# A change to a kernel

A Trainium2 kernel in raw Bass. Each change is traced through the code before it is run; then its result is given, and at the end why.

## The inputs

From the reference program:

~~~python
kernel_name = 'mk_flamingo_gated_d1_seqx_r4_f06d11'
~~~

The reference program's inputs, by name, type and shape:

~~~text
x: float32 [128, 128, 256]
ctx_768: float32 [128, 128, 192]
mask_BxS2_bf1: bool [128, 128]
g_xattn: float32 [1]
g_ffn: float32 [1]
L0_xattn_Wq: float32 [256, 256]
L0_xattn_Wk: float32 [192, 256]
L0_xattn_Wv: float32 [192, 256]
L0_xattn_Wo: float32 [256, 256]
L0_ffn_W1: float32 [1024, 256]
L0_ffn_b1: float32 [1024]
L0_ffn_W2: float32 [256, 1024]
L0_ffn_b2: float32 [256]
~~~

## The kernel

This version passes the check below. Parts that the changes do not touch are left out, as marked.

~~~python
from contextlib import ExitStack
import concourse.bass as bass
from concourse import mybir
F32 = mybir.dt.float32
F16 = mybir.dt.float16
BF16 = mybir.dt.bfloat16
I32 = mybir.dt.int32
U8 = mybir.dt.uint8
ACT = mybir.ActivationFunctionType
ALU = mybir.AluOpType
AX = mybir.AxisListType
HEADS = 16
# ... lines 13 to 16 left out
class Group:
    def __init__(self, half, parity):
        self.half, self.parity = half, parity
    def after(self, k):
        s = self.parity + k
        return Group(self.half + s // 2, s % 2)
# ... lines 23 to 25 left out
    def batch(self, b):
        return self.half * 4 + (2 * self.parity + b)
def bass_gated_cross_attention_ternary_ffn(
    nc: bass.Bass, x, ctx_in, mask, g_xattn, g_ffn, wq, wk, wv, wo, w1, b1, w2, b2, out
):
    B, S, D = x.shape
    C = ctx_in.shape[2]
    FF = w1.shape[0]
# ... lines 34 to 40 stand in the diff
    UNITS = HEADS // UH
    VC = 2 * HD + 1
    VH = HD + 1
    FB = FF // P
    QB = 4
    NQ = B // QB
    SCALE = float(HD) ** -0.5
    HR = 3 * HD
    SR = HR + 2
# ... lines 50 to 56 stand in the diff
    with ExitStack() as top:
        def sem(name):
            return top.enter_context(nc.semaphore(name))
        def sb(name, shape, dt, where=top):
            return where.enter_context(nc.sbuf_tensor(name, shape, dt))
        xres = sb("xres", [P, B, D], F32)
        ident = sb("ident", [P, P], F32)
        ident16 = sb("ident16", [P, P], F16)
        ones = sb("ones", [P, P], F32)
        gates = sb("gates", [P, 4], F32)
        stats = sb("stats", [P, QB, 6], F32)
        meanvar = sb("meanvar", [P, QB, 2], F32)
# ... lines 69 to 105 stand in the diff
        w2_raw = sb("w2_raw", [P, KD, FF], F32, two)
        w_neg = sb("w_neg", [P, FB * D], F16, two)
        w1_t = sb("w1_t", [P, FB, D], F16, two)
        w2_t = sb("w2_t", [P, KD, FF], F16, two)
        w1T = sb("w1T", [P, KD, FF], F16, two)
        w2T = sb("w2T", [P, FB, D], F16, two)
        b1_sb = sb("b1_sb", [P, FB], F32, two)
        b2_sb = sb("b2_sb", [P, D], F32, two)
        b2g = sb("b2g", [P, D], F32, two)
        yln = sb("yln", [P, QB, D], F32, two)
        y16 = [sb(f"y16_{p}", [P, 2, KD, QB * S], F16, two) for p in range(2)]
        hid = [sb(f"hid{p}", [P, QB * S], F32, two) for p in range(HBUF)]
        hidl = [sb(f"hidl{p}", [P, QB * S], F16, two) for p in range(HBUF)]
        ystage = [sb(f"ystage{p}", [P, QB, D], F32, two) for p in range(2)]
        two.close()
        bank = [top.enter_context(nc.psum_tensor(f"bank{i}", [P, 512], F32)) for i in range(8)]
        tr_bank, pj_bank = bank[0], bank[1]
# ... lines 123 to 126 left out
        weights_in = sem("weights_in")
        patterns_set = sem("patterns_set")
        mask_in = sem("mask_in")
        mask_f32 = sem("mask_f32")
        mask_transposed = sem("mask_transposed")
        mask_copied = sem("mask_copied")
        mask_counted = sem("mask_counted")
# ... lines 134 to 159 stand in the diff
        w_transposed, wT_copied = sem("w_transposed"), sem("wT_copied")
        b2_scaled = sem("b2_scaled")
        y_step, y_ready, y_done = sem("y_step"), sem("y_ready"), sem("y_done")
        y_transposed, y_high, y_split = sem("y_transposed"), sem("y_high"), sem("y_split")
        biased = sem("biased")
# ... lines 165 to 168 left out
        def move_parts(sp, g, b, parts, src, dst, moved):
            for i, part in enumerate(parts):
                sp.dma_start(dst[g.parity][i * HD:(i + 1) * HD, b], src[:, part, b]).then_inc(moved[b], 16)
        def move_heads(sp, g, b, split, free):
            if free is not None:
                sp.wait_ge(scored, free)
            sp.wait_ge(q_split, split)
            move_parts(sp, g, b, (0, 1, 0), q16[g.parity], q_rows, q_moved)
            sp.wait_ge(k_split, split)
            move_parts(sp, g, b, (0, 0, 1), k16, k_rows, k_moved)
# ... lines 179 to 183 left out
        def load_ctx(sp, g):
            sp.dma_start(ctx_sb[g.parity][:], ctx_v[:, bass.ds(g.batch(0), 2), :]).then_inc(
                ctx_loaded[g.parity], 16)
        def sp_group(sp, g, left):
            first = isinstance(g.half, int) and g.n == 0
            def held(value):
                return value if isinstance(value, int) else sp.snap(value)
            split1, split2 = held(g.n + 2), held(g.n + 3)
            scored_before = None if first else held(2 * UNITS * g.n)
            scored_b0 = held((g.n + 3) * (2 * UNITS) - 5 * UNITS)
            max_b1, max_b0 = held(g.batch(1) + 1), held(g.batch(0) + 3)
# ... lines 195 to 198 left out
            if left >= 3:
                sp.wait_ge(ctx_transposed, split1)
                load_ctx(sp, g.after(3))
            if left >= 1:
                move_heads(sp, g.after(1), 1, split1, scored_before)
            move_max(sp, g, 1, max_b1)
            if left >= 2:
                move_heads(sp, g.after(2), 0, split2, scored_b0)
            if left >= 1:
                move_max(sp, g.after(1), 0, max_b0)
        def transpose_x(pe, g, tr_free):
            for busy in tr_free:
                pe.wait_ge(*busy)
            pe.wait_ge(ln_done, 2 * (g.n + 1))
            for k in range(KD):
                for b in range(2):
# ... lines 215 to 252 stand in the diff
            n = g.batch(b) * UNITS + u
            if not (isinstance(n, int) and n < 2):
                pe.wait_ge(max_taken, n - 1)
            if u == 0:
                pe.wait_ge(k_moved[b], 16 * 3 * (g.n + 1))
                pe.wait_ge(q_moved[b], 16 * 3 * (g.n + 1))
            for c in range(UH):
                last = pe.matmul(sm_bank[u % 2][:, c * S:(c + 1) * S],
                                 q_rows[g.parity][0:HD, b, u * UH + c, :],
                                 k_rows[g.parity][0:HD, b, u * UH + c, :], start=True, stop=True)
            last.then_inc(rough_scored, 1)
        def transpose_max(pe, g, b, tr_free):
            for busy in tr_free:
                pe.wait_ge(*busy)
            n = g.batch(b)
            pe.wait_ge(max_split, n + 1)
            pe.transpose(tr_bank[0:2 * HEADS, 0:S // 2].bitcast(F16), smax16[:, b, :],
                         ident16[:]).then_inc(max_transposed, 1)
            return [(maxT_copied, n + 1)]
        def scores(pe, g, b, u):
            n = g.batch(b) * UNITS + u
            if u == 0:
                pe.wait_ge(max_moved[b], 16 * (g.n + 1))
            if not (isinstance(n, int) and n < 2):
                pe.wait_ge(exp_done, n - 1)
            for c in range(UH):
                last = pe.matmul(st_bank[u % 2][:, c * S:(c + 1) * S],
                                 k_rows[g.parity][0:SR, b, u * UH + c, :],
                                 q_rows[g.parity][0:SR, b, u * UH + c, :], start=True, stop=True)
            last.then_inc(scored, 1)
        def weigh(pe, g, b, u):
            n = g.batch(b)
# ... lines 285 to 288 left out
            if u == 0 and not (isinstance(n, int) and n < 2):
                pe.wait_ge(norm_done, n - 1)
            for c in range(UH):
                h = u * UH + c
                o = pv_bank[b][:, h * VH:(h + 1) * VH]
                high = prob[u][:].bitcast(BF16)[:, 2 * c * S + 1:2 * (c + 1) * S:2]
                low = probl[u][:, c * S:(c + 1) * S]
                vh, vl = v16[g.parity][:, b, h, 0:VH], v16[g.parity][:, b, h, VH:VC]
                pe.matmul(o, high, vh, start=(h == 0), stop=False, skip_group_check=True)
                pe.matmul(o[:, 0:HD], high, vl, start=False, stop=False, skip_group_check=True)
                pe.matmul(o, low, vh, start=False, stop=False, skip_group_check=True)
                last = pe.matmul(o[:, 0:HD], low, vl, start=False, stop=(h == HEADS - 1), skip_group_check=True)
            last.then_inc(weighed, 1)
        def transpose_attn(pe, n, b, tr_free):
            for busy in tr_free:
                pe.wait_ge(*busy)
            pe.wait_ge(norm_done, n + 1)
            for k in range(KD):
# ... lines 307 to 320 stand in the diff
            pe.wait_ge(consts_set, NC_SETS)
            pe.wait_ge(mask_f32, 1)
            pe.transpose(st_bank[0][:, 0:B], maskT, ident[:]).then_inc(mask_transposed, 1)
            pe.wait_ge(mask_copied, 1)
            pe.matmul(st_bank[1][:, 0:B], ones[:], vmask[:], start=True, stop=True).then_inc(mask_counted, 1)
# ... lines 326 to 333 stand in the diff
            pe.wait_ge(q_split, 1)
            for m in range(KD):
                project_k(pe, g0, m)
            tr = transpose_x(pe, g1, tr)
            pe.wait_ge(k_split, 1)
            for b in range(2):
                project_v(pe, g0, b)
            tr = transpose_ctx(pe, g1, tr)
            pe.wait_ge(v_split, 1)
            for m in range(KD):
                project_q(pe, g1, m)
            tr = transpose_x(pe, g0.after(2), tr)
            for u in range(2):
                rough_scores(pe, g0, 0, u)
            pe.wait_ge(q_split, 2)
            project_k(pe, g1, 0)
            for u in range(2, UNITS):
                rough_scores(pe, g0, 0, u)
            project_k(pe, g1, 1)
            transpose_max(pe, g0, 0, tr)
            for u in range(2):
                rough_scores(pe, g0, 1, u)
        def pe_group(pe, g, left):
            first = isinstance(g.half, int) and g.n == 0
            before, g1, g2 = g.after(-1), g.after(1), g.after(2)
            tr = [(maxT_copied, 1)] if first else []
# ... lines 360 to 384 left out
            if left >= 2:
                pe.wait_ge(q_split, g.n + 3)
# ... lines 387 to 394 left out
            if left >= 1:
                rough_scores(pe, g1, 0, 3)
            scores(pe, g, 1, 1)
            weigh(pe, g, 0, 3)
            if left >= 3:
                tr = transpose_x(pe, g.after(3), tr)
            if left >= 1:
                rough_scores(pe, g1, 1, 0)
            scores(pe, g, 1, 2)
            weigh(pe, g, 1, 0)
            if left >= 1:
                tr = transpose_max(pe, g1, 0, tr)
                if left >= 2:
                    pe.wait_ge(k_split, g.n + 3)
                else:
                    pe.wait_ge(v_split, g.n + 1)
                project_v(pe, g1, 0)
            if left >= 1:
                rough_scores(pe, g1, 1, 1)
            scores(pe, g, 1, 3)
            weigh(pe, g, 1, 1)
            tr = transpose_attn(pe, g.batch(0), 0, tr)
            if left >= 1:
                project_v(pe, g1, 1)
            if left == 0:
                tr = project_out(pe, g.batch(0), tr)
                for u in range(2, UNITS):
# ... lines 422 to 427 stand in the diff
                act.wait_ge(x_transposed, g.n)
            for b in range(2):
                r = 2 * g.parity + b
                act.activation(xln[:, b, :], row_of(g.batch(b)), ACT.Identity, bias=norm[:, 1, r:r + 1],
                               scale=norm[:, 0, r:r + 1]).then_inc(ln_done, 1)
        def copy_xT(act, g):
# ... lines 434 to 460 stand in the diff
                act.wait_ge(weighed, 2 * UNITS * (g.n - 1))
            act.wait_ge(masks_picked, g.n + 1)
            for b in range(2):
                last = act.activation(v16[g.parity][:, b, :, 0:HD],
                                      pj_bank[:, b * D:(b + 1) * D].rearrange("p (h d) -> p h d", h=HEADS),
                                      ACT.Identity, bias=0.0, scale=masks[g.parity][:, b:b + 1])
            last.then_inc(v_high, 1)
        def copy_maxT(act, g, b):
            n = g.batch(b)
            act.wait_ge(max_transposed, n + 1)
            if not (isinstance(g.half, int) and g.n == 0):
                act.wait_ge(max_moved[b], 16 * g.n)
            act.copy(smaxT[b][:],
                     tr_bank[0:2 * HEADS, 0:S // 2].bitcast(F16)).then_inc(maxT_copied, 1)
        def exponentials(act, g, b, u):
            n = g.batch(b) * UNITS + u
            act.wait_ge(scored, n + 1)
            if not (isinstance(n, int) and n < UNITS):
                act.wait_ge(weighed, n - (UNITS - 1))
            act.activation(prob[u][:], st_bank[u % 2][:], ACT.Exp, bias=0.0,
                           scale=masks[g.parity][:, 2 + b:3 + b]).then_inc(exp_done, 1)
        def copy_attnT(act, n):
# ... lines 483 to 495 stand in the diff
            high_k(act, g0)
            copy_xT(act, g1)
            high_v(act, g0)
            copy_ctxT(act, g1)
            apply_x(act, g0.after(2))
            high_q(act, g1)
            copy_xT(act, g0.after(2))
            copy_maxT(act, g0, 0)
            high_k(act, g1)
        def act_group(act, g, left):
            first = isinstance(g.half, int) and g.n == 0
            g1, g2, g3 = g.after(1), g.after(2), g.after(3)
            exponentials(act, g, 0, 0)
            exponentials(act, g, 0, 1)
            if left >= 2:
                copy_ctxT(act, g2)
                high_q(act, g2)
# ... lines 513 to 515 left out
            if not first:
                copy_attnT(act, g.batch(0) - 1)
            if left >= 3:
                apply_x(act, g3)
            if left >= 2:
                high_k(act, g2)
# ... lines 522 to 534 left out
        def ln_part(dve, i, rows, step, base, ready):
# ... lines 536 to 545 left out
            elif i == 2:
                dve.tensor_scalar(half, meanvar[:, :, 1], EPS, -0.5, ALU.add, ALU.mult)
                last = dve.tensor_scalar(t, meanvar[:, :, 1], EPS, None, ALU.add)
            elif i == 3:
                last = dve.tensor_scalar(y.bitcast(I32), t.bitcast(I32), -0.5, RSQRT_SEED, ALU.mult, ALU.add)
            elif i == LN_PARTS - 1:
                dve.scalar_tensor_tensor(norm[:, 1, :], meanvar[:, :, 0], -1.0, norm[:, 0, :], ALU.mult,
                                         ALU.mult).then_inc(ready, 1)
                return
            elif i % 3 == 1:
                last = dve.tensor_tensor(t, y, y, ALU.mult)
            elif i % 3 == 2:
                last = dve.tensor_tensor(t, t, half, ALU.mult)
            else:
                last = dve.scalar_tensor_tensor(norm[:, 0, :] if i == LN_PARTS - 2 else y, t, 1.5, y, ALU.add,
                                                ALU.mult)
            last.then_inc(step, 1)
        def row_of(batch):
            return xres[:, bass.ds(batch, 1), :].rearrange("p o d -> p (o d)")
        def norm_x(dve, half, parts):
            for i in parts:
                if i == 0:
                    dve.wait_ge(x_in, 16 * (half + 1))
                if i == LN_PARTS - 2 and not (isinstance(half, int) and half == 0):
# ... lines 570 to 586 stand in the diff
            for c, source in ((0, vmask), (2, escale)):
                last = pool.tensor_tensor(masks[g.parity][:, c:c + 2], source[:, bass.ds(g.batch(0), 2)],
                                          ones[:, 0:2], ALU.mult)
# ... lines 590 to 596 stand in the diff
            dve.wait_ge(v_high, g.n + 1)
            for b in range(2):
                last = dve.scalar_tensor_tensor(
                    v16[g.parity][:, b, :, VH:VC],
                    pj_bank[:, b * D:(b + 1) * D].rearrange("p (h d) -> p h d", h=HEADS),
                    masks[g.parity][:, b:b + 1], v16[g.parity][:, b, :, 0:HD], ALU.mult, ALU.subtract)
            last.then_inc(v_split, 1)
        def take_max(dve, g, b, u):
            n = g.batch(b) * UNITS + u
            dve.wait_ge(rough_scored, n + 1)
            dve.tensor_reduce(smax[:, b, u * UH:(u + 1) * UH],
                              sm_bank[u % 2][:].rearrange("p (h j) -> p h j", h=UH), AX.X,
                              ALU.max).then_inc(max_taken, 1)
        def round_max(dve, g, b):
            n = g.batch(b)
            dve.wait_ge(max_taken, (n + 1) * UNITS)
            dve.tensor_scalar(smax16[:, b, 0:HEADS], smax[:, b, :], 1.0 / MAX_UNIT, None,
                              ALU.mult).then_inc(max_rounded, 1)
        def low_max(dve, g, b):
            n = g.batch(b)
            dve.wait_ge(max_rounded, n + 1)
            dve.scalar_tensor_tensor(smax16[:, b, HEADS:2 * HEADS], smax[:, b, :], 1.0 / MAX_UNIT,
                                     smax16[:, b, 0:HEADS], ALU.mult, ALU.subtract).then_inc(max_split, 1)
        def pv_of(b):
            return pv_bank[b][:, 0:HEADS * VH].rearrange("p (h c) -> p h c", h=HEADS)
        def sum_weighed(dve, n, b):
            dve.wait_ge(weighed, (n + 1) * UNITS)
            if not (isinstance(n, int) and n < 2):
                dve.wait_ge(attn_transposed, n - 1)
            dve.reciprocal(rsum[:, b, :], pv_of(b)[:, :, HD]).then_inc(norm_read, 1)
        def normalise(dve, n, b):
            dve.wait_ge(norm_read, n + 1)
            dve.tensor_tensor(attn[b][:], pv_of(b)[:, :, 0:HD],
                              rsum[:, b, :].unsqueeze(2).to_broadcast([P, HEADS, HD]),
# ... lines 631 to 639 stand in the diff
            g0, g1 = Group(0, 0), Group(0, 1)
# ... lines 641 to 668 stand in the diff
            low_max(dve, g0, 0)
            low_k(dve, g1)
            for u in range(2):
                take_max(dve, g0, 1, u)
        def dve_group(dve, g, left):
            first = isinstance(g.half, int) and g.n == 0
            g1, g2 = g.after(1), g.after(2)
            def norm(i):
                if left == 0:
                    norm_y(dve, Group(0, 0), (i,))
# ... lines 679 to 684 stand in the diff
            norm(1)
            take_max(dve, g, 1, 3)
            round_max(dve, g, 1)
            norm(2)
            low_max(dve, g, 1)
            norm(3)
            if not first:
                sum_weighed(dve, g.batch(0) - 1, 1)
                norm(4)
                normalise(dve, g.batch(0) - 1, 1)
# ... lines 695 to 700 stand in the diff
                take_max(dve, g1, 0, 0)
            norm(6)
# ... lines 703 to 708 stand in the diff
            if left >= 2:
                low_k(dve, g2)
            norm(9)
            if not first:
                add_attention(dve, g.batch(0) - 1)
            norm(10)
            if left >= 1:
                take_max(dve, g1, 0, 3)
                round_max(dve, g1, 0)
                norm(11)
# ... lines 719 to 724 stand in the diff
            if left >= 1:
                take_max(dve, g1, 1, 0)
            norm(13)
            if left >= 1:
# ... lines 729 to 739 stand in the diff
            pool.wait_ge(exp_done, n + 1)
            pool.tensor_tensor(probl[u][:], prob[u][:], prob[u][:].bitcast(BF16)[:, 1::2],
                               ALU.subtract).then_inc(prob_split, 1)
        def pool_group(pool, g, left):
            for b in range(2):
                for u in range(UNITS):
                    low_prob(pool, g, b, u)
                    if b == 1 and u == 0 and left >= 1:
                        pick_masks(pool, g.after(1))
# ... lines 749 to 761 left out
        def sum_weights(dve, i):
            dve.wait_ge(ffn_in, 16 * 2)
            dve.tensor_reduce(wstat[:, i:i + 1], (w1_raw, w2_raw)[i][:].rearrange("p a b -> p (a b)"), AX.X,
                              ALU.add, apply_absolute_value=True).then_inc(w_step, 1)
        def thresholds(dve):
# ... lines 767 to 770 left out
            dve.tensor_scalar(wstat[:, 4:6], wstat[:, 2:4], -1.0, None, ALU.mult).then_inc(w_step, 1)
            dve.wait_ge(w_step, 4)
        def make_ternary(dve, i):
            raw, tern = ((w1_raw, w1_t), (w2_raw, w2_t))[i]
# ... lines 775 to 779 left out
            dve.scalar_tensor_tensor(tern[:].rearrange("p a b -> p (a b)"), flat, wstat[:, 2 + i:3 + i],
                                     w_neg[:], ALU.is_gt, ALU.subtract).then_inc(w_ternary, 1)
        def scale_b2(dve):
            dve.wait_ge(ffn_b2_in, 16)
            dve.tensor_scalar(b2g[:], b2_sb[:], gate_f, None, ALU.mult).then_inc(b2_scaled, 1)
        def prepare_weights_pe(pe):
            pe.wait_ge(w_step, 2)
            pe.matmul(h_bank[0][:, 0:2], ones[:], wstat[:, 0:2], start=True, stop=True).then_inc(w_summed, 1)
# ... lines 788 to 805 left out
        def prepare_weights_act(act):
            flat = [w1T[:, k, :] for k in range(KD)] + [
                w2T[:, 4 * q:4 * q + 4, :].rearrange("p f d -> p (f d)") for q in range(FB // 4)]
            for q, dst in enumerate(flat):
                act.wait_ge(w_transposed, q + 1)
                act.copy(dst, y_bank[0][q % 2][:].bitcast(F16)).then_inc(wT_copied, 1)
# ... lines 812 to 815 left out
        def norm_y(dve, g, parts):
            for i in parts:
                if i == LN_PARTS - 2:
                    if isinstance(g.half, int) and g.n == 0:
                        dve.wait_ge(ln_done, B)
                    else:
                        dve.wait_ge(y_done, QB * g.n)
                rows = [row_of(g.n * QB + b) for b in range(QB)] if i == 0 else ()
                ln_part(dve, i, rows, y_step, g.n * (LN_PARTS - 1), y_ready)
        def apply_y(act, g, batches):
            act.wait_ge(y_ready, g.n + 1)
            if not (isinstance(g.half, int) and g.n == 0):
                act.wait_ge(y_transposed, KD * g.n)
            for b in batches:
                act.activation(yln[:, b, :], row_of(g.n * QB + b), ACT.Identity, bias=norm[:, 1, b:b + 1],
                               scale=norm[:, 0, b:b + 1]).then_inc(y_done, 1)
        def transpose_y(pe, g):
            pe.wait_ge(y_done, QB * (g.n + 1))
            for k in range(KD):
                if not (isinstance(g.half, int) and g.n == 0):
                    pe.wait_ge(y_split, KD * g.n)
# ... lines 837 to 839 left out
        def high_y(act, g):
            for k in range(KD):
                act.wait_ge(y_transposed, KD * g.n + (k + 1))
                if k == 0 and not (isinstance(g.half, int) and g.n < 2):
                    act.wait_ge(h_made, FB * (g.n - 1))
                act.copy(y16[g.parity][:, 0, k, :], yt_bank[k][:]).then_inc(y_high, 1)
        def low_y(dve, g):
            for k in range(KD):
                dve.wait_ge(y_high, KD * g.n + (k + 1))
                dve.tensor_tensor(y16[g.parity][:, 1, k, :], yt_bank[k][:], y16[g.parity][:, 0, k, :],
                                  ALU.subtract).then_inc(y_split, 1)
        def hidden(pe, g, f):
            n = g.n * FB + f
            if f == 0:
                pe.wait_ge(y_split, KD * (g.n + 1))
# ... lines 855 to 863 left out
        def gelu(act, g, f):
            n = g.n * FB + f
            act.wait_ge(h_made, n + 1)
            if not (isinstance(n, int) and n < HBUF):
                act.wait_ge(h_used, n - (HBUF - 1))
            act.activation(hid[f % HBUF][:], h_bank[f % 2][:], ACT.Gelu, bias=b1_sb[:, f:f + 1]).then_inc(gelu_done, 1)
        def low_h(dve, g, f):
            n = g.n * FB + f
            dve.wait_ge(gelu_done, n + 1)
            dve.tensor_tensor(hidl[f % HBUF][:], hid[f % HBUF][:], hid[f % HBUF][:].bitcast(BF16)[:, 1::2],
                              ALU.subtract).then_inc(h_split, 1)
# ... lines 875 to 886 left out
        def pe_step(pe, g, left):
            first = isinstance(g.half, int) and g.n == 0
# ... lines 889 to 902 left out
        def act_step(act, g, left):
            first = isinstance(g.half, int) and g.n == 0
# ... lines 905 to 911 left out
        def add_y(dve, g, batches):
            dve.wait_ge(h_used, FB * (g.n + 1))
# ... lines 914 to 916 left out
            for b in batches:
                o = y_bank[g.parity][b // 2][:, (b % 2) * D:(b % 2 + 1) * D]
                dve.scalar_tensor_tensor(ystage[g.parity][:, b, :], o, gate_f,
                                         xres[:, bass.ds(g.n * QB + b, 1), :].rearrange("p o d -> p (o d)"),
                                         ALU.mult, ALU.add).then_inc(y_added, 1)
        def dve_step(dve, g, left):
            first = isinstance(g.half, int) and g.n == 0
            for f in range(FB):
                low_h(dve, g, f)
                if f < 4 and left >= 1:
                    norm_y(dve, g.after(1), (range(0, 2), range(2, 6), range(6, 10), range(10, LN_PARTS))[f])
                if f in (4, 5) and not first:
                    add_y(dve, g.after(-1), range((f - 4) * QB // 2, (f - 3) * QB // 2))
                if f == FB - 2 and left >= 1:
                    low_y(dve, g.after(1))
            if left == 0:
                add_y(dve, g, range(QB))
        def pool_step(pool, g, left):
            pool.wait_ge(y_done, QB * (g.n + 1))
            rows = xres[:, bass.ds(g.n * QB, QB), :]
            pool.tensor_tensor(rows, rows, b2g[:].unsqueeze(1).to_broadcast([P, QB, D]), ALU.add).then_inc(biased, 1)
        def sp_step(sp, g, left):
            sp.wait_ge(y_added, QB * (g.n + 1))
            sp.dma_start(out_v[:, bass.ds(g.n * QB, QB), :], ystage[g.parity][:]).then_inc(y_out[g.parity], 16)
        block = top.enter_context(nc.Block())
        @block.sync
        def _(sp):
            sp.dma_start(escale[:].bitcast(U8)[:, 0:S], mask).then_inc(mask_in, 16)
# ... lines 945 to 955 stand in the diff
            sp.wait_ge(ln_ready, 1)
            load_x(sp, 1)
            sp.wait_ge(ctx_transposed, 1)
            load_ctx(sp, Group(1, 0))
            sp.wait_ge(k_rows_set, 2)
# ... lines 961 to 971 left out
            sp.wait_ge(x1_done, B)
            with nc.allow_non_contiguous_dma(reason="1024 biases, one a row"):
# ... lines 974 to 979 left out
        def _(pool):
            pool.memset(ident[:], 0.0).then_inc(consts_set, 1)
# ... lines 982 to 985 left out
            pool.tensor_copy(ident16[:], ident[:]).then_inc(consts_set, 1)
# ... lines 987 to 1004 left out
        def _(act):
            act_first(act)
            over_groups(act, act_group, 2)
            act.wait_ge(x1_done, B)
# ... lines 1009 to 1013 left out
        def _(dve):
            dve_first(dve)
            over_groups(dve, dve_group, 2)
            dve.wait_ge(x1_done, B)
# ... lines 1018 to 1044 left out
~~~

## The check

Each version is built for the chip and then run in the instruction-level simulator with its race detector on. The run must end, and the outputs must be finite and agree with the reference within bounds. A version can fail by a data race, a semaphore race, a deadlock, NaN or inf, wrong values, a read of memory that it has not written, or a refusal by the build. The simulator fills memory that was never written with NaN and refuses most reads of bytes that still belong to an earlier tile.

## Change 1, to the kernel above

~~~diff
--- before.py
+++ after.py
@@ -34,7 +34,8 @@
     P = 128
     HD = D // HEADS
     KD = D // P
-    C1 = C - P
+    CK = C // 2
+    WS = 64.0
     T = 2 * S
     NG = B // 2
     UH = 4
@@ -50,7 +51,7 @@
     MAX_UNIT = 64.0
     LAG = 2
     HBUF = 4
-    assert S == P and D == KD * P and 0 < C1 <= P and UH * S == 512 and B % 8 == 0 and FB % HBUF == 0
+    assert S == P and D == KD * P and CK <= P and C == 2 * CK and UH * S == 512 and B % 8 == 0 and FB % HBUF == 0
     x_v = x.rearrange("b s d -> s b d")
     out_v = out.rearrange("b s d -> s b d")
     ctx_v = ctx_in.rearrange("b s c -> s b c")
@@ -69,37 +70,40 @@
         rstd = sb("rstd", [P, 3, QB], F32)
         norm = sb("norm", [P, 2, QB], F32)
         wstat = sb("wstat", [P, 8], F32)
-        gate_x, gate_f = gates[:, 2:3], gates[:, 3:4]
+        gate_xw, gate_f = gates[:, 0:1], gates[:, 3:4]
         one = ExitStack()
         q_rows, k_rows = [None] * 2, [None] * 2
         for p in range(2):
             q_rows[p] = sb(f"q_rows{p}", [SR, 2, HEADS, S], F16, one)
             k_rows[p] = sb(f"k_rows{p}", [64, 2, HEADS, S], F16, one)
-        wq_sb = sb("wq_sb", [P, KD, D], F32, one)
-        wk_sb = sb("wk_sb", [P, 2, D], F32, one)
-        wv_sb = sb("wv_sb", [P, 2, D], F32, one)
-        wo_sb = sb("wo_sb", [P, KD, D], F32, one)
+        wq16 = sb("wq16", [P, 2, KD, D], F16, one)
+        wk16 = sb("wk16", [CK, 2, 2, D], F16, one)
+        wv16 = sb("wv16", [CK, 2, 2, D], F16, one)
+        wo16 = sb("wo16", [P, 2, KD, D], F16, one)
+        vone = sb("vone", [P, HEADS], F32, one)
         vmask = sb("vmask", [P, B], F32, one)
         escale = sb("escale", [P, B], F32, one)
         masks = [sb(f"masks{p}", [P, 4], F32, one) for p in range(2)]
         ctx_sb = [sb(f"ctx_sb{p}", [P, 2, C], F32, one) for p in range(2)]
         xln = sb("xln", [P, 2, D], F32, one)
-        xlnT = sb("xlnT", [P, KD, T], F32, one)
-        ctxT = [sb(f"ctxT{p}", [P, 2, T], F32, one) for p in range(2)]
+        xT16 = sb("xT16", [P, 2, KD, T], F16, one)
+        ctxT16 = [sb(f"ctxT16_{p}", [CK, 2, 2, T], F16, one) for p in range(2)]
         q16 = [sb(f"q16_{p}", [P, 2, 2, KD, S], F16, one) for p in range(2)]
         k16 = sb("k16", [P, 2, 2, KD, S], F16, one)
         v16 = [sb(f"v16_{p}", [P, 2, HEADS, VC], F16, one) for p in range(2)]
         prob = [sb(f"prob{p}", [P, UH * S], F32, one) for p in range(UNITS)]
         probl = [sb(f"probl{p}", [P, UH * S], F16, one) for p in range(UNITS)]
         wq_raw = prob[0][:].rearrange("p (k n) -> p k n", k=KD)
-        wk_raw = prob[1][:].rearrange("p (k n) -> p k n", k=2)
+        wk_raw = prob[1][0:CK].rearrange("p (k n) -> p k n", k=2)
+        wv_raw = prob[2][0:CK].rearrange("p (k n) -> p k n", k=2)
+        wo_raw = prob[3][:].rearrange("p (k n) -> p k n", k=KD)
         smax = sb("smax", [P, 2, HEADS], F32, one)
         smax16 = sb("smax16", [P, 2, 2 * HEADS], F16, one)
         smaxT = [sb(f"smaxT{p}", [2 * HEADS, S], F16, one) for p in range(2)]
         rsum = sb("rsum", [P, 2, HEADS], F32, one)
         attn = [sb(f"attn{p}", [P, HEADS, HD], F32, one) for p in range(2)]
-        attnT = sb("attnT", [P, KD, S], F32, one)
-        maskT = attnT[:, 0, :]
+        attnT16 = sb("attnT16", [P, 2, KD, S], F16, one)
+        maskT = attn[0][:].rearrange("p h d -> p (h d)")[:, 0:P]
         one.close()
         two = ExitStack()
         w1_raw = sb("w1_raw", [P, FB, D], F32, two)
@@ -134,26 +138,26 @@
         mask_set = sem("mask_set")
         masks_picked, v_masked = sem("masks_picked"), sem("v_masked")
         gates_in = sem("gates_in")
-        gates_set = sem("gates_set")
+        gates_set, gate_scaled = sem("gates_set"), sem("gate_scaled")
         x_in = sem("x_in")
         ctx_loaded = [sem(f"ctx_loaded{p}") for p in range(2)]
         ln_step = sem("ln_step")
         ln_ready, ln_done = sem("ln_ready"), sem("ln_done")
-        x_transposed, xT_copied = sem("x_transposed"), sem("xT_copied")
-        ctx_transposed, ctxT_copied = sem("ctx_transposed"), sem("ctxT_copied")
+        x_transposed, xT_high, xT_split = sem("x_transposed"), sem("xT_high"), sem("xT_split")
+        ctx_transposed, ctxT_high, ctxT_split = sem("ctx_transposed"), sem("ctxT_high"), sem("ctxT_split")
         q_made, q_high, q_split = sem("q_made"), sem("q_high"), sem("q_split")
         k_made, k_high, k_split = sem("k_made"), sem("k_high"), sem("k_split")
         v_made, v_high, v_split = sem("v_made"), sem("v_high"), sem("v_split")
         q_moved = [sem(f"q_moved{b}") for b in range(2)]
         k_moved = [sem(f"k_moved{b}") for b in range(2)]
-        weights_permuted = sem("weights_permuted")
+        weights_high, weights_split = sem("weights_high"), sem("weights_split")
         rough_scored, max_taken = sem("rough_scored"), sem("max_taken")
         max_rounded, max_split = sem("max_rounded"), sem("max_split")
         max_transposed, maxT_copied = sem("max_transposed"), sem("maxT_copied")
         max_moved = [sem(f"max_moved{b}") for b in range(2)]
         scored, exp_done, prob_split = sem("scored"), sem("exp_done"), sem("prob_split")
         weighed, norm_read, norm_done = sem("weighed"), sem("norm_read"), sem("norm_done")
-        attn_transposed, attnT_copied = sem("attn_transposed"), sem("attnT_copied")
+        attn_transposed, attnT_high, attnT_split = sem("attn_transposed"), sem("attnT_high"), sem("attnT_split")
         projected, x1_done = sem("projected"), sem("x1_done")
         ffn_in, b1_in, ffn_b2_in = sem("ffn_in"), sem("b1_in"), sem("ffn_b2_in")
         w_step, w_summed, w_ternary = sem("w_step"), sem("w_summed"), sem("w_ternary")
@@ -215,38 +219,48 @@
                     last = pe.transpose(tr_bank[:, k * T + b * S:k * T + (b + 1) * S],
                                         xln[:, b, k * P:(k + 1) * P], ident[:])
             last.then_inc(x_transposed, 1)
-            return [(xT_copied, g.n + 1)]
+            return [(xT_split, g.n + 1)]
         def transpose_ctx(pe, g, tr_free):
             for busy in tr_free:
                 pe.wait_ge(*busy)
             pe.wait_ge(ctx_loaded[g.parity], 16 * (g.half + 1))
-            for b in range(2):
-                pe.transpose(tr_bank[:, b * S:(b + 1) * S], ctx_sb[g.parity][:, b, 0:P], ident[:])
-            for b in range(2):
-                last = pe.transpose(tr_bank[0:C1, T + b * S:T + (b + 1) * S],
-                                    ctx_sb[g.parity][:, b, P:C], ident[:])
+            for k in range(2):
+                for b in range(2):
+                    last = pe.transpose(tr_bank[0:CK, k * T + b * S:k * T + (b + 1) * S],
+                                        ctx_sb[g.parity][:, b, k * CK:(k + 1) * CK], ident[:])
             last.then_inc(ctx_transposed, 1)
-            return [(ctxT_copied, g.n + 1)]
+            return [(ctxT_split, g.n + 1)]
+        SPLIT = ((0, 0), (0, 1), (1, 0))
+        def by_batch(m):
+            return pj_bank[:].rearrange("p (b m s) -> p m b s", m=KD, b=2)[:, m]
         def project_q(pe, g, m):
             if m == 0:
-                pe.wait_ge(xT_copied, g.n + 1)
+                pe.wait_ge(xT_split, g.n + 1)
             for k in range(KD):
-                last = pe.matmul(pj_bank[:, m * T:(m + 1) * T], wq_sb[:, k, m * P:(m + 1) * P],
-                                 xlnT[:, k, :], start=(k == 0), stop=(k == KD - 1))
+                for i, (wp, xp) in enumerate(SPLIT):
+                    last = pe.matmul(by_batch(m), wq16[:, wp, k, m * P:(m + 1) * P],
+                                     xT16[:, xp, k, :].rearrange("p (b s) -> p b s", b=2),
+                                     start=(k == 0 and i == 0 and m == 0), stop=(k == KD - 1 and i == 2),
+                                     skip_group_check=True)
             if m == KD - 1:
                 last.then_inc(q_made, 1)
         def project_k(pe, g, m):
             if m == 0:
-                pe.wait_ge(ctxT_copied, g.n + 1)
-            for k, rows in enumerate((P, C1)):
-                last = pe.matmul(pj_bank[:, m * T:(m + 1) * T], wk_sb[0:rows, k, m * P:(m + 1) * P],
-                                 ctxT[g.parity][0:rows, k, :], start=(k == 0), stop=(k == 1))
+                pe.wait_ge(ctxT_split, g.n + 1)
+            for k in range(2):
+                for i, (wp, xp) in enumerate(SPLIT):
+                    last = pe.matmul(by_batch(m), wk16[:, wp, k, m * P:(m + 1) * P],
+                                     ctxT16[g.parity][:, xp, k, :].rearrange("p (b s) -> p b s", b=2),
+                                     start=(k == 0 and i == 0 and m == 0), stop=(k == 1 and i == 2),
+                                     skip_group_check=True)
             if m == KD - 1:
                 last.then_inc(k_made, 1)
         def project_v(pe, g, b):
-            for k, rows in enumerate((P, C1)):
-                last = pe.matmul(pj_bank[:, b * D:(b + 1) * D], ctxT[g.parity][0:rows, k, b * S:(b + 1) * S],
-                                 wv_sb[0:rows, k, :], start=(k == 0), stop=(k == 1))
+            for k in range(2):
+                for i, (wp, xp) in enumerate(SPLIT):
+                    last = pe.matmul(pj_bank[:, b * D:(b + 1) * D], ctxT16[g.parity][:, xp, k, b * S:(b + 1) * S],
+                                     wv16[:, wp, k, :], start=(k == 0 and i == 0 and b == 0),
+                                     stop=(k == 1 and i == 2), skip_group_check=True)
             if b == 1:
                 last.then_inc(v_made, 1)
         def rough_scores(pe, g, b, u):
@@ -307,14 +321,15 @@
                 last = pe.transpose(tr_bank[:, k * S:(k + 1) * S],
                                     attn[b][:].rearrange("p h d -> p (h d)")[:, k * P:(k + 1) * P], ident[:])
             last.then_inc(attn_transposed, 1)
-            return [(attnT_copied, n + 1)]
+            return [(attnT_split, n + 1)]
         def project_out(pe, n, tr_free):
             for busy in tr_free:
                 pe.wait_ge(*busy)
-            pe.wait_ge(attnT_copied, n + 1)
+            pe.wait_ge(attnT_split, n + 1)
             for k in range(KD):
-                last = pe.matmul(tr_bank[:, 0:D], attnT[:, k, :], wo_sb[:, k, :], start=(k == 0),
-                                 stop=(k == KD - 1))
+                for i, (wp, xp) in enumerate(SPLIT):
+                    last = pe.matmul(tr_bank[:, 0:D], attnT16[:, xp, k, :], wo16[:, wp, k, :],
+                                     start=(k == 0 and i == 0), stop=(k == KD - 1 and i == 2))
             last.then_inc(projected, 1)
             return [(x1_done, n + 1)]
         def pe_first(pe):
@@ -326,8 +341,7 @@
             g0, g1 = Group(0, 0), Group(0, 1)
             pe.wait_ge(ln_done, 2)
             tr = transpose_x(pe, g0, [])
-            pe.wait_ge(weights_in, 16 * 6)
-            pe.wait_ge(weights_permuted, 4)
+            pe.wait_ge(weights_split, 4)
             for m in range(KD):
                 project_q(pe, g0, m)
             tr = transpose_ctx(pe, g0, tr)
@@ -422,6 +436,10 @@
                     weigh(pe, g, 1, u)
                 tr = transpose_attn(pe, g.batch(1), 1, tr)
                 project_out(pe, g.batch(1), tr)
+        def permuted(w, m):
+            return w[:, m * P:(m + 1) * P].rearrange("p (d j) -> p d j", d=HD)
+        def permuted_raw(raw, m):
+            return raw.rearrange("p (j m d) -> p m d j", m=KD, d=HD)[:, m]
         def apply_x(act, g):
             act.wait_ge(ln_ready, g.half + 1)
             if not (isinstance(g.half, int) and g.n == 0):
@@ -434,27 +452,26 @@
             act.wait_ge(x_transposed, g.n + 1)
             if not (isinstance(g.half, int) and g.n == 0):
                 act.wait_ge(q_made, g.n)
-            act.copy(xlnT[:].rearrange("p k t -> p (k t)"), tr_bank[:]).then_inc(xT_copied, 1)
+            act.copy(xT16[:, 0].rearrange("p k t -> p (k t)"), tr_bank[:]).then_inc(xT_high, 1)
         def copy_ctxT(act, g):
             act.wait_ge(ctx_transposed, g.n + 1)
             if not (isinstance(g.half, int) and g.n < 2):
                 act.wait_ge(v_made, g.n - 1)
-            act.copy(ctxT[g.parity][:, 0, :], tr_bank[:, 0:T])
-            act.copy(ctxT[g.parity][0:C1, 1, :], tr_bank[0:C1, T:2 * T]).then_inc(ctxT_copied, 1)
-        def by_batch(psum):
-            return psum[:].rearrange("p (m b s) -> p b m s", m=KD, b=2)
+            act.copy(ctxT16[g.parity][:, 0].rearrange("p k t -> p (k t)"), tr_bank[0:CK, :]).then_inc(ctxT_high, 1)
         def high_q(act, g):
             act.wait_ge(q_made, g.n + 1)
             if not (isinstance(g.half, int) and g.n < 2):
                 for b in range(2):
                     act.wait_ge(q_moved[b], 16 * 3 * (g.n - 1))
-            act.copy(q16[g.parity][:, 0], by_batch(pj_bank)).then_inc(q_high, 1)
+            act.activation(q16[g.parity][:, 0].rearrange("p b m s -> p (b m s)"), pj_bank[:], ACT.Identity, bias=0.0,
+                           scale=1.0 / WS).then_inc(q_high, 1)
         def high_k(act, g):
             act.wait_ge(k_made, g.n + 1)
             if not (isinstance(g.half, int) and g.n == 0):
                 for b in range(2):
                     act.wait_ge(k_moved[b], 16 * 3 * g.n)
-            act.copy(k16[:, 0], by_batch(pj_bank)).then_inc(k_high, 1)
+            act.activation(k16[:, 0].rearrange("p b m s -> p (b m s)"), pj_bank[:], ACT.Identity, bias=0.0,
+                           scale=1.0 / WS).then_inc(k_high, 1)
         def high_v(act, g):
             act.wait_ge(v_made, g.n + 1)
             if not (isinstance(g.half, int) and g.n < 2):
@@ -483,13 +500,25 @@
             act.wait_ge(attn_transposed, n + 1)
             if not (isinstance(n, int) and n == 0):
                 act.wait_ge(projected, n)
-            act.copy(attnT[:].rearrange("p k t -> p (k t)"), tr_bank[:, 0:KD * S]).then_inc(attnT_copied, 1)
+            act.copy(attnT16[:, 0].rearrange("p k t -> p (k t)"), tr_bank[:, 0:KD * S]).then_inc(attnT_high, 1)
+        def high_weights(act):
+            act.wait_ge(weights_in, 16 * 4)
+            for i, (raw, w) in enumerate(((wq_raw, wq16), (wk_raw, wk16), (wv_raw, wv16), (wo_raw, wo16))):
+                for k in range(2):
+                    if i >= 2:
+                        last = act.activation(w[:, 0, k, :], raw[:, k, :], ACT.Identity, bias=0.0, scale=WS)
+                        continue
+                    for m in range(KD):
+                        last = act.activation(permuted(w[:, 0, k], m), permuted_raw(raw[:, k], m), ACT.Identity,
+                                              bias=0.0, scale=WS)
+                last.then_inc(weights_high, 1)
         def act_first(act):
             g0, g1 = Group(0, 0), Group(0, 1)
             apply_x(act, g0)
             act.wait_ge(gates_in, 32)
             act.activation(gates[:, 2:4], gates[:, 0:2], ACT.Tanh).then_inc(gates_set, 1)
             copy_xT(act, g0)
+            high_weights(act)
             high_q(act, g0)
             copy_ctxT(act, g0)
             apply_x(act, g1)
@@ -570,17 +599,41 @@
                     dve.wait_ge(ln_done, QB * half)
                 rows = [row_of(half * QB + b) for b in range(QB)] if i == 0 else ()
                 ln_part(dve, i, rows, ln_step, half * (LN_PARTS - 1), ln_ready)
+        def low_x(dve, g):
+            dve.wait_ge(xT_high, g.n + 1)
+            dve.tensor_tensor(xT16[:, 1].rearrange("p k t -> p (k t)"), tr_bank[:],
+                              xT16[:, 0].rearrange("p k t -> p (k t)"), ALU.subtract).then_inc(xT_split, 1)
+        def low_ctx(dve, g):
+            dve.wait_ge(ctxT_high, g.n + 1)
+            dve.tensor_tensor(ctxT16[g.parity][:, 1].rearrange("p k t -> p (k t)"), tr_bank[0:CK, :],
+                              ctxT16[g.parity][:, 0].rearrange("p k t -> p (k t)"),
+                              ALU.subtract).then_inc(ctxT_split, 1)
+        def low_attn(dve, n):
+            dve.wait_ge(attnT_high, n + 1)
+            dve.tensor_tensor(attnT16[:, 1].rearrange("p k t -> p (k t)"), tr_bank[:, 0:KD * S],
+                              attnT16[:, 0].rearrange("p k t -> p (k t)"), ALU.subtract).then_inc(attnT_split, 1)
         def low_q(dve, g):
             dve.wait_ge(q_high, g.n + 1)
-            for b in range(2):
-                last = dve.tensor_tensor(q16[g.parity][:, 1, b], by_batch(pj_bank)[:, b], q16[g.parity][:, 0, b],
-                                         ALU.subtract)
-            last.then_inc(q_split, 1)
+            dve.scalar_tensor_tensor(q16[g.parity][:, 1].rearrange("p b m s -> p (b m s)"), pj_bank[:], 1.0 / WS,
+                                     q16[g.parity][:, 0].rearrange("p b m s -> p (b m s)"), ALU.mult,
+                                     ALU.subtract).then_inc(q_split, 1)
         def low_k(dve, g):
             dve.wait_ge(k_high, g.n + 1)
-            for b in range(2):
-                last = dve.tensor_tensor(k16[:, 1, b], by_batch(pj_bank)[:, b], k16[:, 0, b], ALU.subtract)
-            last.then_inc(k_split, 1)
+            dve.scalar_tensor_tensor(k16[:, 1].rearrange("p b m s -> p (b m s)"), pj_bank[:], 1.0 / WS,
+                                     k16[:, 0].rearrange("p b m s -> p (b m s)"), ALU.mult,
+                                     ALU.subtract).then_inc(k_split, 1)
+        def low_weights(dve):
+            for i, (raw, w) in enumerate(((wq_raw, wq16), (wk_raw, wk16), (wv_raw, wv16), (wo_raw, wo16))):
+                dve.wait_ge(weights_high, i + 1)
+                for k in range(2):
+                    if i >= 2:
+                        last = dve.scalar_tensor_tensor(w[:, 1, k, :], raw[:, k, :], WS, w[:, 0, k, :], ALU.mult,
+                                                        ALU.subtract)
+                        continue
+                    for m in range(KD):
+                        last = dve.scalar_tensor_tensor(permuted(w[:, 1, k], m), permuted_raw(raw[:, k], m), WS,
+                                                        permuted(w[:, 0, k], m), ALU.mult, ALU.subtract)
+                last.then_inc(weights_split, 1)
         def pick_masks(pool, g):
             if not (isinstance(g.half, int) and g.n < 2):
                 pool.wait_ge(weighed, 2 * UNITS * (g.n - 1))
@@ -590,7 +643,7 @@
             last.then_inc(masks_picked, 1)
             pool.wait_ge(masks_picked, g.n + 1)
             for b in range(2):
-                last = pool.tensor_tensor(v16[g.parity][:, b, :, HD], ones[:, 0:HEADS],
+                last = pool.tensor_tensor(v16[g.parity][:, b, :, HD], vone[:],
                                           masks[g.parity][:, b:b + 1].to_broadcast([P, HEADS]), ALU.mult)
             last.then_inc(v_masked, 1)
         def low_v(dve, g):
@@ -631,9 +684,12 @@
                               ALU.mult).then_inc(norm_done, 1)
         def add_attention(dve, n):
             dve.wait_ge(projected, n + 1)
+            if isinstance(n, int) and n == 0:
+                dve.wait_ge(gate_scaled, 1)
             row = xres[:, bass.ds(n, 1), :].rearrange("p o d -> p (o d)")
-            dve.scalar_tensor_tensor(row, tr_bank[:, 0:D], gate_x, row, ALU.mult, ALU.add).then_inc(x1_done, 1)
+            dve.scalar_tensor_tensor(row, tr_bank[:, 0:D], gate_xw, row, ALU.mult, ALU.add).then_inc(x1_done, 1)
         def dve_first(dve):
+            dve.memset(vone[:], WS)
             dve.memset(ones[:], 1.0).then_inc(consts_set, 1)
             dve.wait_ge(mask_in, 16)
             dve.tensor_copy(maskT, escale[:].bitcast(U8)[:, 0:B]).then_inc(mask_f32, 1)
@@ -641,28 +697,26 @@
             norm_x(dve, 0, range(LN_PARTS))
             dve.wait_ge(mask_transposed, 1)
             dve.tensor_copy(vmask[:], st_bank[0][:, 0:B]).then_inc(mask_copied, 1)
-            dve.wait_ge(weights_in, 16 * 6)
-            for raw, w in ((wq_raw, wq_sb), (wk_raw, wk_sb)):
-                for k in range(2):
-                    rows = C1 if raw is wk_raw and k == 1 else P
-                    for m in range(KD):
-                        last = dve.tensor_copy(
-                            w[0:rows, k, m * P:(m + 1) * P].rearrange("p (d j) -> p d j", d=HD),
-                            raw[0:rows, k, :].rearrange("p (j m d) -> p m d j", m=KD, d=HD)[:, m])
-                    last.then_inc(weights_permuted, 1)
             dve.wait_ge(mask_counted, 1)
             dve.tensor_scalar(maskT, st_bank[1][:, 0:B], 0.5, None, ALU.is_lt)
             dve.tensor_scalar(escale[:], st_bank[1][:, 0:B], 0.5, SCALE, ALU.is_gt, ALU.mult).then_inc(mask_f32, 1)
             dve.wait_ge(mask_f32, 2)
             dve.tensor_tensor(vmask[:], vmask[:], maskT, ALU.max).then_inc(mask_set, 1)
             dve.wait_ge(mask_set, 1)
+            low_x(dve, g0)
+            low_weights(dve)
             low_q(dve, g0)
             dve.wait_ge(gates_set, 1)
+            dve.tensor_scalar(gates[:, 0:1], gates[:, 2:3], 1.0 / WS, None, ALU.mult).then_inc(gate_scaled, 1)
+            low_ctx(dve, g0)
             low_k(dve, g0)
+            low_x(dve, g1)
             norm_x(dve, 1, range(0, LN_PARTS - 2))
             low_v(dve, g0)
             norm_x(dve, 1, range(LN_PARTS - 2, LN_PARTS))
+            low_ctx(dve, g1)
             low_q(dve, g1)
+            low_x(dve, g0.after(2))
             for u in range(UNITS):
                 take_max(dve, g0, 0, u)
             round_max(dve, g0, 0)
@@ -679,6 +733,8 @@
                 if g.parity == 0 and left >= 4:
                     norm_x(dve, g.half + 2, (i,))
             norm(0)
+            if not first:
+                low_attn(dve, g.batch(0) - 2)
             take_max(dve, g, 1, 2)
             if not first:
                 add_attention(dve, g.batch(0) - 2)
@@ -695,6 +751,7 @@
             else:
                 norm(4)
             if left >= 2:
+                low_ctx(dve, g2)
                 low_q(dve, g2)
             norm(5)
             if left >= 1:
@@ -703,6 +760,8 @@
             if left >= 1:
                 take_max(dve, g1, 0, 1)
             norm(7)
+            if not first:
+                low_attn(dve, g.batch(0) - 1)
             if left >= 1:
                 take_max(dve, g1, 0, 2)
             norm(8)
@@ -719,6 +778,8 @@
                 low_max(dve, g1, 0)
             else:
                 norm(11)
+            if left >= 3:
+                low_x(dve, g.after(3))
             sum_weighed(dve, g.batch(0), 0)
             norm(12)
             normalise(dve, g.batch(0), 0)
@@ -729,11 +790,13 @@
                 take_max(dve, g1, 1, 1)
                 low_v(dve, g1)
             if left == 0:
+                low_attn(dve, g.batch(0))
                 sum_weights(dve, 0)
                 add_attention(dve, g.batch(0))
                 sum_weighed(dve, g.batch(1), 1)
                 sum_weights(dve, 1)
                 normalise(dve, g.batch(1), 1)
+                low_attn(dve, g.batch(1))
                 add_attention(dve, g.batch(1))
         def low_prob(pool, g, b, u):
             n = g.batch(b) * UNITS + u
@@ -945,11 +1008,9 @@
             load_x(sp, 0)
             load_ctx(sp, Group(0, 0))
             sp.dma_start(wq_raw, wq.rearrange("(k p) n -> p k n", p=P)).then_inc(weights_in, 16)
-            sp.dma_start(wk_raw[:, 0, :], wk[0:P, :]).then_inc(weights_in, 16)
-            sp.dma_start(wk_raw[0:C1, 1, :], wk[P:C, :]).then_inc(weights_in, 16)
-            sp.dma_start(wv_sb[:, 0, :], wv[0:P, :]).then_inc(weights_in, 16)
-            sp.dma_start(wv_sb[0:C1, 1, :], wv[P:C, :]).then_inc(weights_in, 16)
-            sp.dma_start(wo_sb[:], wo.rearrange("(k p) n -> p k n", p=P)).then_inc(weights_in, 16)
+            sp.dma_start(wk_raw, wk.rearrange("(k p) n -> p k n", p=CK)).then_inc(weights_in, 16)
+            sp.dma_start(wv_raw, wv.rearrange("(k p) n -> p k n", p=CK)).then_inc(weights_in, 16)
+            sp.dma_start(wo_raw, wo.rearrange("(k p) n -> p k n", p=P)).then_inc(weights_in, 16)
             load_ctx(sp, Group(0, 1))
             sp.dma_start(gates[:, 0:1], g_xattn.partition_broadcast(P)).then_inc(gates_in, 16)
             sp.dma_start(gates[:, 1:2], g_ffn.partition_broadcast(P)).then_inc(gates_in, 16)
~~~

### Trace

1. Inventory, in the diff's order.
 - Constants: `C1` goes; `CK = C // 2` and `WS = 64.0` come, with a new assert.
 - Buffers: fp32 weights become fp16 high/low pairs `wq16`, `wk16`, `wv16`, `wo16`. `vone` is new. `xT16`, `ctxT16` and `attnT16` replace fp32 tiles. Raw weights sit in `prob[0..3]`. `maskT` moves to `attn[0]`. `gate_xw` is `gates[:, 0:1]`.
 - Semaphores: `xT_copied`, `ctxT_copied` and `attnT_copied` each split into `*_high` and `*_split`; `weights_high`, `weights_split` and `gate_scaled` are new.
 - PE: three-term matmuls, `pj_bank` laid out as (b m s), one `start` per bank use, a new ctx transpose split.
 - ACT: high copies, 1/WS on q and k, `high_weights`.
 - DVE: `low_x`, `low_ctx`, `low_attn`, `low_weights`, gate scaling; fp32 weight permutation removed.
 - Pool: `vone[:]` replaces `ones[:, 0:HEADS]`.
 - SP: four weight DMAs in place of six.

2. Shapes. `UH * S == 512` gives S=128. `KD * T` fills a 512-column bank, so D=256, KD=2, HD=16, SR=50. The copy of `escale...[:, 0:B]` into a 128-wide `maskT` gives B=128. `attn[0]` flattened has 256 columns, so `[:, 0:P]` fits.

3. Does SBUF still hold it?
 - Top: 131072 for `xres`, 512+256+512 for the constants, 256 for the small tiles: 132608.
 - Phase one, with C=192 from the input list: rows 32768; weights 4·2048=8192; `vone` 64; masks and scales 1056; `ctx_sb` 3072; `xln` 2048; `xT16` 2048; `ctxT16` 4096; q16 4096; k16 2048; v16 4224; prob 8192; probl 4096; max tiles and `rsum` 896; attn 2048; `attnT16` 1024. Total 79968.
 - The sum is 212576 against about 212,800 (about 208 KiB). Every replaced tile keeps its byte count, so growth is 64 bytes and about 220 remain. Small padding fits. Phase two is about 71.7 KB, smaller. The space holds for this C.

4. Raw weights. SP sends four DMAs on `weights_in`, and ACT waits `16 * 4`, the full count. DVE reads the same raw bytes after `weights_high, i + 1`, which follows ACT's wait. PE waits `weights_split, 4`, and `low_weights` increments once per i, giving exactly 4. The first `exponentials` overwrites `prob[u]` only after `scored`, which follows q, which follows `weights_split` 4. The raw reads are over by then.

5. Permutation. `permuted` gives [P,16,8] of 128 columns; `permuted_raw` splits 256 as j=8, m=2, d=16 and picks m, also [P,16,8]. For wk both sides have CK partitions. This matches the removed DVE copy. All operands start at partition 0, so no DVE pair crosses quadrants.

6. PSUM bits on `pj_bank`.
 - `project_q` m=0, k=0, i=0 has `start=True`. The Trainium skill's PSUM page says this clears the bits of the whole 2 KiB bank. It writes columns 0-127 and 256-383, and five further matmuls add.
 - m=1 writes 128-255 and 384-511 with no start: the bits are clear, so the first overwrites and the rest add.
 - If m=1 had a start it would only clear finished bits; without one, no stale sum enters.
 - `project_v` b=0 starts; b=1 columns are clear as well. `rough_scores` between the two parts uses `sm_bank`.
 - `project_out` is one uninterrupted group in `tr_bank`.

7. Layout. `q16[:, 0]` is (b, m, s), and `by_batch(m)` writes b·256+m·128+s, so the flat copy agrees. ctx: columns k·CK onward land at k·T+b·S in partitions 0..CK-1, and `wk.rearrange("(k p) n -> p k n", p=CK)` pairs with that. No unwritten row is read, since every new tile has CK partitions and is fully written.

8. Scale. q and k: 64 out, 1/64 in both high and low. v stays at 64v, and the sum column is `vone`=64 times the mask, so the reciprocal cancels 64. `wo16` is 64·wo, and `gate_xw` is tanh/64. `gates[:, 0:1]` is overwritten only after `gates_set`, hence after Tanh read it. `add_attention` at n=0 waits `gate_scaled`. Values of some hundreds fit fp16.

9. Is `vone` seen by Pool? Its memset carries no increment but precedes the `ones` memset, which increments `consts_set`, on the same strict-FIFO DVE. The `mask_set` chain lies later on that queue too. Pool's lines ahead of its first `pick_masks` are left out, but Pool already needs `escale` and `vmask` from that later chain.

10. `maskT` on `attn[0]`: PE reads it before `mask_transposed`, and DVE waits for that before rewriting. `normalise` is much later on DVE.

11. `tr_bank` handover, first trips. PE writes x0; ACT copies, `xT_high`=1; DVE subtracts, `xT_split`=1; PE's ctx transpose waits `(xT_split, 1)`. ctx0 gives `ctxT_split`=1, then x1, ctx1, x2 in turn. ACT and DVE never read together, because low waits on high. `xT16` is rewritten after `q_made, g.n`, `ctxT16` after `v_made, g.n - 1`, `attnT16` after `projected, n`.

12. Deadlock in the prologue?
 - DVE: low_x0, low_weights, low_q0, gate, low_ctx0, low_k0, low_x1, norm, low_v0, norm, low_ctx1, low_q1, low_x2, take_max.
 - ACT: xT0, weights, q0, ctx0, apply1, k0, xT1, v0, ctx1, apply2, q1, xT2, maxT.
 - PE: x0, q0, ctx0, k0, x1, v0, ctx1, q1, x2, rough.
 - The second norm part waits `ln_done` 4, met by apply1. apply2 waits `ln_ready` 2, ahead of low_ctx1 on DVE. `load_x(sp, 1)` follows only `ln_ready` 1. The three orders agree.

13. Middle trip, g.n=2. `low_attn(2)` waits for ACT's copy of batch 2, whose `norm_done` came in the previous trip. The line holding that copy is left out. `low_ctx` g4 follows `normalise(3)` and `add_attention(2)`, and ACT copies ctx before attn. `low_attn(3)` waits for ACT's copy of batch 3, which needs `normalise(3)`, already issued. `low_x` g5 sits after `low_max(g1, 0)` and before `sum_weighed`. PE's `transpose_x` g5 comes after `rough_scores(g1, 0, 3)`, whose maxima are taken earlier, and `transpose_max` finds both `xT_split` and `max_split`. No cycle appears in the printed lines.

14. Last trip, left=0: PE transposes batch 126 and waits `attnT_split` 127. DVE runs `low_attn`, sums, add, sum, normalise, `low_attn` for 127, add. The order matches. `w1_raw` and `w2_raw` still cover exactly the two `q_rows`, so their early load touches no new tile.

15. Weighing. No fault was found. The riskiest new access is DVE's second read of `tr_bank` in `low_x`, `low_ctx` and `low_attn` before PE reuses the bank; it is closed by `return [(xT_split, g.n + 1)]` and its siblings, and by `pe.wait_ge(attnT_split, n + 1)`. Residual risk lies in the space margin of about 220 bytes and the unseen queue lines. The forecast is a pass.

Verdict before the run: it passes the check (chance of passing: 86 in 100).

### Result

The version passed the check. It also gave the right result on a Trainium2 chip.

## Why change 1 passed

A near version failed with a data race:

~~~text
RaceCondition: Single-core race (core 0)
WRITE(xln) without proper synchronization with prior op READ(xln) which is PE instruction #1, but this WRITE is only synchronized with PE instructions through #0.
Prior Instruction I-698 :  PE Matmult wait:S[mask_f32]>=1 out=[dt.float32@bank4_set:[[512, 128], [1, 128]]] in=[dt.float32@ident_set:[[128, 128], [1, 128]], dt.float32@xln_set+256:[[512, 128], [1, 128]]] start_tensor_calc=True stop_tensor_calc=True is_transpose=True tile_size=(128, 128) tile_position=(0, 0)  update:S[mask_transposed]++1
[cut]
~~~

From that version to this one:

~~~diff
--- before.py
+++ after.py
@@ -104,5 +104,5 @@
         attn = [sb(f"attn{p}", [P, HEADS, HD], F32, one) for p in range(2)]
         attnT16 = sb("attnT16", [P, 2, KD, S], F16, one)
-        maskT = xln[:, 1, 0:P]
+        maskT = attn[0][:].rearrange("p h d -> p (h d)")[:, 0:P]
         one.close()
         two = ExitStack()
~~~

The place at risk is the scratch `maskT`, which PE transposes early. It now lies in `attn[0]` (`maskT = attn[0][:].rearrange("p h d -> p (h d)")[:, 0:P]`). The printed lines show no ACT write to that tile. DVE rewrites it only after `dve.wait_ge(mask_transposed, 1)` (and later `mask_counted`), and `normalise` follows on the same queue.

The near version had `maskT = xln[:, 1, 0:P]`. Its message names a READ of `xln_set+256` by the PE Matmult that updates `mask_transposed`, against a WRITE of `xln`. The WRITE instruction is not printed; in the printed lines the only writer of that part of `xln` with no wait that covers the read is ACT's `apply_x(act, g0)` for b=1. That call waits only on `ln_ready`, which DVE can raise before PE has read the mask. `mask_f32` orders DVE's write before PE's read, not PE's read before ACT's write.

In the kernel before the change, `maskT` lay in `attnT`, whose ACT writer `copy_attnT` waits on `attn_transposed`, a later PE increment.

The deciding rule comes from the message and the code: overwriting needs a wait that covers the prior read on another engine. The architecture skill page says that engines synchronize only through semaphores. The changed handovers of `tr_bank` also close, through `xT_split`, `ctxT_split` and `attnT_split`.

The trace in hindsight. Step 10 decided the mask scratch, step 11 the bank handovers. At least two statements are false. Step 7 says that every new tile has CK partitions; that holds for `wk16`, `wv16` and `ctxT16`, while `wq16`, `wo16`, `vone`, `xT16` and `attnT16` have P. Step 14 says `w1_raw` and `w2_raw` "cover exactly the two `q_rows`". The loop allocates `q_rows0`, `k_rows0`, `q_rows1`, `k_rows1`, each 8192 bytes, so the two raw tiles fall on `q_rows0` and `k_rows0`. The forecast depends on neither. Step 3's sum recounts to 212576, with about 220 left, at C=192; the pass settles that the space suffices. Step 9 leaned on left-out Pool lines, step 13 on the left-out ACT copy, and step 14 on left-out load lines; the simulator pass settles these for the checker, and on the chip only the right result is known.

To carry over. When a scratch view is moved onto another tile, list every writer of the new host tile on all engines and find, for each, a wait that covers the last read of the scratch; the wait that ordered the filling of the scratch does not do this.
